# A change to a kernel

A Trainium2 kernel in raw Bass. Each change is traced through the code before it is run; then its result is given, and at the end why.

## The inputs

The reference program's inputs, by name, type and shape:

~~~text
x: float32 [64, 256, 256]
ctx_1024: float32 [64, 77, 256]
L0_attn_Wq: float32 [256, 256]
L0_attn_Wk: float32 [256, 256]
L0_attn_Wv: float32 [256, 256]
L0_xattn_wq: float32 [256, 256]
L0_xattn_bq: float32 [256]
L0_xattn_wk: float32 [256, 256]
L0_xattn_bk: float32 [256]
L0_xattn_wv: float32 [256, 256]
L0_xattn_bv: float32 [256]
L0_xattn_wo: float32 [256, 256]
L0_xattn_bo: float32 [256]
L0_ffn_w_gate: float32 [1024, 256]
L0_ffn_w_up: float32 [1024, 256]
L0_ffn_w_down: float32 [256, 1024]
L1_attn_qkv_w: float32 [768, 256]
L1_attn_qkv_b: float32 [768]
L1_attn_proj_w: float32 [256, 256]
L1_attn_proj_b: float32 [256]
L1_ffn_Wq: float32 [256, 256]
L1_ffn_bq: float32 [256]
L1_ffn_Wk: float32 [256, 256]
L1_ffn_bk: float32 [256]
L1_ffn_Wv: float32 [256, 256]
L1_ffn_bv: float32 [256]
L1_ffn_Wp: float32 [256, 256]
L1_ffn_bp: float32 [256]
L1_ffn_Wr: float32 [15, 256]
L1_ffn_br: float32 [15]
L1_ffn_Ws: float32 [2, 256]
L1_ffn_bs: float32 [2]
L1_ffn_temperature: float32 [16, 1, 1]
L1_ffn_query_embedding: float32 [16, 1, 16]
~~~

## The kernel

This version passes the check below. Parts that the changes do not touch are left out, as marked.

~~~python
from contextlib import ExitStack
import concourse.bass as bass
import numpy as np
from concourse import mybir
ALU = mybir.AluOpType
ACT = mybir.ActivationFunctionType
AX = mybir.AxisListType
F32 = mybir.dt.float32
BF16 = mybir.dt.bfloat16
P = 128
D = 256
S = 256
C = 77
H = 16
HD = D // H
FC = D // P
QT = S // P
# ... lines 18 to 31 left out
KEYS = {"A1": S, "A2": C, "A3": S, "A4": S}
# ... lines 33 to 78 left out
    p = [("core", att, s, p) for p in range(core_steps(att))]
# ... lines 80 to 82 left out
def after_core(att, s):
    steps = [("norm", att, s, 0), ("norm", att, s, 1)]
    if att == "A4":
        steps += [("oT", att, s), ("gate", att, s), ("oproj", att, s)]
    elif att != "A1":
        steps += [("oT", att, s), ("oproj", att, s)]
    return steps + [("ln", att, s)]
def mlp(s):
    f = ("F", s)
    return [("fq",) + f, ("xqT",) + f, ("gu",) + f + (0, 0), ("gu",) + f + (0, 1), ("hq",) + f + (0,),
            ("gu",) + f + (1, 0), ("gu",) + f + (1, 1), ("hT",) + f + (0,), ("hq",) + f + (1,),
            ("hT",) + f + (1,), ("down",) + f, ("ln",) + f]
def entry(phase, s):
    if phase == "A":
        return before_core("A1", s) + [("fetch", "A", s)] + core("A1", s) + after_core("A1", s) + [("store", "A1", s)]
    if phase == "B":
        q2, k2, v2, *rest2 = before_core("A2", s)
        return ([k2, v2, ("xT", "B", s), q2] + rest2 + core("A2", s) + after_core("A2", s) + mlp(s)
                + [("store", "F", s)])
    if phase == "C":
        return ([("xT", "C", s)] + before_core("A3", s) + [("fetch", "C", s)] + core("A3", s) + after_core("A3", s)
                + [("store", "A3", s), ("xT", "A3", s), ("dist", "A3", s), ("store", "D", s)])
    return ([("path", "E", s), ("expand", "E", s), ("ln", "E", s), ("xT", "E", s)] + before_core("A4", s) + core("A4", s)
            + after_core("A4", s) + [("store", "A4", s)])
def last_use(phase, s):
    return {"A": ("v", "A1", s), "B": ("norm", "A2", s, 0), "C": ("norm", "A3", s, 0),
            "D": ("expand", "E", s)}[phase]
ORDER = {
    "A": ("000031110002030102003011333211010111221201211312230221212210002023312202200133231233131322"
          "303133122203303333"),
    "B": ("303232331303231030120310322321303033312131331212320130213111122013221223021132020133002211"
          "03230210203310200012131202230101001022032012010101"),
    "C": ("230030000310101100102132100111311001031213121123302212122202011320222310333223332102032012"
          "130233231312023013313322302331002220103232013203101310"),
    "D": ("221203033331301300230103201333220332132301122131023220000213212232121101013312121211310210"
          "13210122310212003000130233102210100013001323323203"),
}
AHEAD = {"A": (8, 4, 1, 0), "B": (21, 21, 30, 32), "C": (13, 6, 7, 1), "D": (28, 33, 6, 14)}
def turn_of(phase, s):
    chain, cut, load = entry(phase, s), AHEAD[phase][s], ("load", phase, s)
    used = chain.index(last_use(phase, s))
    late = [load] + chain[cut:] if used < cut else chain[cut:used + 1] + [load] + chain[used + 1:]
    return late + chain[:cut]
def orders(phase):
    streams = range(STREAMS[phase])
    turns = [iter(turn_of(phase, s)) for s in streams]
    body = [next(turns[int(digit)]) for digit in ORDER[phase]]
    assert len(body) == sum(len(turn_of(phase, s)) for s in streams)
    ahead = {step for s in streams for step in entry(phase, s)[:AHEAD[phase][s]]}
    before = [("load", phase, s) for s in streams] + [step for step in body if step in ahead]
    after = [step for step in body if step not in ahead and step[0] != "load"]
# ... lines 134 to 143 stand in the diff
    return []
def signals(step):
    kind, att = step[0], step[1]
    if kind in ("load", "store", "fetch"):
        return []
    token_q = att in ("A3", "A4")
    queries, keys = ["q_rounded", "q_ready"], ["k_rounded", "k_ready"]
    return {
# ... lines 152 to 154 left out
        "rot": ["pool_step", "rotated", "dve_step", "k_rotated"] if att == "A3" else ["squared", "norms2"] + ["pool_step"] * 3
# ... lines 156 to 159 left out
        "shift": ["q_shifted"] * 2,
        "core": ["scores_ready", "probs_ready"] * 4,
        "pv": ["weighted"],
        "take": ["out_taken"],
# ... lines 164 to 170 stand in the diff
        "fq": ["dve_step"] * 8 + ["xq_ready"],
        "xqT": ["xqT_ready"],
        "gu": ["tanh_ready", "gated", "hid_ready"],
        "hq": ["dve_step"] * 6 + ["hq_ready"],
        "hT": ["hqT_ready"],
        "down": ["down_taken"],
        "dist": ["pool_step", "squares_ready", "dist_ready"],
        "path": ["dve_step", "path_ready"],
        "expand": ["x4_used"],
    }[kind]
def emptied_by(use):
    kind = use[0]
    if kind == "pv":
# ... lines 184 to 189 stand in the diff
    if kind == "gu":
        return "gated" if use[-1] == "gate" else "hid_ready"
    if kind == "q":
        return "q_tokens" if att in ("A3", "A4") else "q_ready"
    if kind == "k":
        return "q_tokens" if att == "A3" else "k_ready"
# ... lines 196 to 202 stand in the diff
        self.line = line
        self.at, self.total, self.bank, self.banks = {}, {x: 0 for x in SIGNALS}, {}, [0] * BANKS
        self.turn, self.freed, self.core_before, self.group, self.freed_by = [], {}, {}, {}, {}
        latest, seen_steps, in_bank, cores = {}, {}, [None] * BANKS, []
        uses = 0
        for n, step in enumerate(line):
# ... lines 209 to 212 left out
            for x in signals(step):
                self.total[x] += 1
                self.at[n, x, seen.get(x, 0)] = self.at[n, x, -1] = self.total[x]
                seen[x] = seen.get(x, 0) + 1
            for use in bank_uses(step):
                b = uses % BANKS
                uses += 1
                self.banks[b] += step[0] != "pv"
                self.bank[n, use] = (b, self.banks[b])
                self.freed[n, use] = in_bank[b]
                in_bank[b] = (n, use)
            if step[0] == "core":
                self.group[n] = len(cores) % GROUPS
                self.core_before[n] = cores[-1] if cores else None
                if len(cores) >= GROUPS:
                    _, att, s, p = line[cores[-GROUPS]]
                    self.freed_by[n] = ("pv", att, s, octet_of(att, p))
                cores.append(n)
def build(nc, nb, io, out):
    stack = ExitStack()
    with stack:
        def sem(name):
            return stack.enter_context(nc.semaphore(name))
        def sb(name, shape, dt=F32, where=stack):
            return where.enter_context(nc.sbuf_tensor(name, shape, dt))
# ... lines 238 to 243 left out
        x_loaded = [sem(f"x_loaded{s}") for s in range(STREAMS["A"])]
        ctx_loaded = [sem(f"ctx_loaded{s}") for s in range(STREAMS["C"])]
        tokens_stored = {p: [sem(f"tokens_stored_{p}{s}") for s in range(STREAMS[p])] for p in PASSES}
        dist_stored = [sem(f"dist_stored{s}") for s in range(STREAMS["C"])]
# ... lines 248 to 253 left out
        found_ready, turn_ready, answer_ready = sem("found_ready"), sem("turn_ready"), sem("answer_ready")
        pj = [stack.enter_context(nc.psum_tensor(f"pj{i}", [P, HALF], F32)) for i in range(BANKS)]
        st = [stack.enter_context(nc.psum_tensor(f"st{i}", [P, HALF], F32)) for i in range(4)]
        x_dram = {p: nc.dram_tensor(f"x_{p}_scratch", [nb, P, QT * D], F32, kind="Internal").ap() for p in "ABC"}
# ... lines 258 to 264 stand in the diff
        wg, wu = sb("wg", [P, FC, HID], BF16), sb("wu", [P, FC, HID], BF16)
        wd = sb("wd", [P, HC, D], BF16)
        wq_inv = sb("wq_inv", [P, 3])
        ones_b = sb("ones_b", [P, S], BF16)
        ident, ident_b = sb("ident", [P, P]), sb("ident_b", [P, P], BF16)
        mask = sb("mask", [P, 4])
        rope_cos, rope_sin = sb("rope_cos", [P, QT, HD]), sb("rope_sin", [P, QT, HD])
        neg_half = sb("neg_half", [P, S])
        ones = sb("ones", [P, S])
        power = sb("power", [P, QT * H])
        twice = sb("twice", [P, S])
        def mask_col(i, n=P):
            return mask[0:n, i:i + 1]
        with ExitStack() as setup:
            wf = [sb(f"wf{i}", [P, 2048], F32, setup) for i in range(3)]
            wt = sb("wt", [P, 2048], F32, setup)
            small = sb("setup_small", [P, 16], F32, setup)
# ... lines 282 to 289 stand in the diff
                      (ident[:], io["ident"]), (mask[:], io["mask"]),
                      (rope_cos[:].rearrange("p t d -> p (t d)"), io["rope_cos"]),
                      (rope_sin[:].rearrange("p t d -> p (t d)"), io["rope_sin"])]
            @block.sync
            def _(sp):
                for dst, src in loads:
                    sp.dma_start(dst, src).then_inc(consts_loaded, 16)
# ... lines 297 to 309 left out
            def _(act):
                act.wait_ge(consts_loaded, 16 * len(loads))
# ... lines 312 to 317 left out
            def _(dve):
# ... lines 319 to 325 left out
                link(dve.tensor_tensor_scan(twice[:], ones[:], wt[:, 0:S], -2.0, ALU.mult, ALU.add))
                dve.wait_ge(consts_loaded, 16 * len(loads))
                for i in range(3):
                    link(dve.tensor_reduce(small[:, i:i + 1], wf[i][:], AX.X, ALU.add,
# ... lines 330 to 334 left out
                for i, q in enumerate((wg, wu, wd)):
                    flat = q[:].rearrange("p a b -> p (a b)")
                    link(dve.tensor_scalar(wt[:], wf[i][:], small[:, 6 + i:7 + i], MAGIC, ALU.mult, ALU.add))
# ... lines 338 to 342 left out
                link(dve.tensor_tensor(temp_sp[:], spx[:, 3, :], spx[:, 2, :], ALU.add))
                link(dve.tensor_tensor(qe_sp[:], qe_sp[:], temp_sp[:].unsqueeze(2).to_broadcast([P, H, HD]),
                                       ALU.mult))
        class Tiles:
            def __init__(self, phase, where):
                def each(name, shape, dt=F32):
                    return [sb(f"{phase}{name}_{s}", shape, dt, where) for s in range(STREAMS[phase])]
                def views(of, pattern, **sizes):
                    return [t[:].rearrange(pattern, **sizes) for t in of]
# ... lines 352 to 358 stand in the diff
                keys, nt = KEYS[att], tiles_of(att)
                self.x0, self.x = each("x0", [P, QT, D]), each("x", [P, QT, D])
                self.ke = [each(f"k{e}", [P, FC, keys]) for e in range(2)]
                self.qe2 = each("q", [P, 2, FC, S])
                self.qe = [part(self.qe2, e) for e in range(2)]
                self.kb = each("kb", [P, FC, keys], BF16)
                self.qb = [each(f"qb{e}", [P, FC, S], BF16) for e in range(2)]
                self.vv = each("v", [P, nt, H, VW])
                self.mp = each("mp", [P, QT, FC, P])
                self.rc = each("rc", [P, QT, H])
                self.stats, self.mv = each("stats", [P, QT, 6]), each("mv", [P, QT, 2])
                self.ve, self.rstd = each("ve", [P, QT, 2]), each("rstd", [P, QT, 2])
                self.pr = [[sb(f"{phase}pr{i}_{g}", [P, QT, S], F32, where) for g in range(4)] for i in range(GROUPS)]
                if phase == "A":
                    self.x0T, self.outT, self.at = each("x0T", [P, FC, S]), each("outT", [P, H // 4, S]), each("at", [P, QT, D])
                    self.res = self.at
                else:
                    self.xT, self.res = each("xT", [P, FC, S]), each("res", [P, QT, D])
                if phase == "B":
                    self.outT, self.at, self.atT = each("outT", [P, H // 4, S]), each("at", [P, QT, D]), each("atT", [P, FC, S])
                    self.ctxT = each("ctxT", [P, FC, C])
                    self.xq, self.xqT = each("xq", [P, QT, D], BF16), each("xqT", [P, FC, S], BF16)
# ... lines 381 to 383 left out
                    self.xq_f = self.at
                    self.hqT = [t[:].rearrange("p g n -> p (g n)").bitcast(BF16).rearrange(
                        "p (t j n) -> p t j n", t=QT, j=HC) for t in self.outT]
                if phase in "CD":
                    self.qk, self.qr = each("qk", [P, 2, QT, D]), each("qr", [P, 2, QT, D])
                    self.outT = views(self.qk, "p i t d -> p (i t) d")
                    self.at, self.atT = part(self.qr, 0), part(self.qr, 1)
                if phase == "C":
                    self.ctxT, self.csq, self.dist = each("ctxT", [P, FC, C]), each("csq", [P, FC, C]), each("dist", [C, S])
                    self.xsq, self.r2, self.r3 = self.qe[0], self.res, self.ke[0]
                if phase == "D":
                    self.path, self.ctx = each("path", [C, S]), each("ctx", [C, D])
                    self.ends = each("ends", [C, 2])
                    self.sq = views(part(self.qk, 1), "p t (h d) -> p (t h) d", h=H)
                    self.nrm = each("nrm", [P, 2, QT, H])
                    self.lg, self.ex = each("lg", [P, QT, H + 1]), each("ex", [P, QT, H + 1])
                    self.top, self.gs = each("top", [P, QT, 8]), each("gs", [P, 16, QT])
        def segment(phase, tiles, line, base, where):
            counts = Counts(line)
            att, w, row, split = PASSES[phase][0], tiles.w, tiles.row, tiles.split
            x0, x, vv, kb, qb, mp, outT = tiles.x0, tiles.x, tiles.vv, tiles.kb, tiles.qb, tiles.mp, tiles.outT
            rc, at, res, stats, mv = tiles.rc, tiles.at, tiles.res, tiles.stats, tiles.mv
            ve, rstd, pr, ke, qe = tiles.ve, tiles.rstd, tiles.pr, tiles.ke, tiles.qe
            if phase == "A":
                x0T = tiles.x0T
            else:
                xT, atT = tiles.xT, tiles.atT
            if phase == "B":
                ctxT, xq, xqT, hq, qsc = tiles.ctxT, tiles.xq, tiles.xqT, tiles.hq, tiles.qsc
                th, hid, xq_f, hqT = tiles.th, tiles.hid, tiles.xq_f, tiles.hqT
            if phase in "CD":
                qk, qr = tiles.qk, tiles.qr
# ... lines 416 to 421 stand in the diff
            class Clock:
                def __init__(self, eng):
                    self.eng, self.n, self.step, self.turn, self.latest, self.seen = eng, None, None, None, {}, {}
# ... lines 425 to 427 left out
                def wait(self, name, step, nth=-1):
                    if step in self.latest:
                        self.eng.wait_ge(sems[name], base[name] + counts.at[self.latest[step], name, nth])
                def tell(self, ins, name, step):
                    n = self.seen.get(name, 0)
                    assert step == self.step and (self.n, name, n) in counts.at, (name, step, n)
                    self.seen[name] = n + 1
                    ins.then_inc(sems[name], 1)
                def link(self, ins, name):
                    n = self.seen.get(name, 0)
# ... lines 438 to 444 stand in the diff
                    self.eng.wait_ge(bank_full[b], base["bank"][b] + k)
                def wait_bank_free(self, use):
                    before = counts.freed[self.n, use]
# ... lines 448 to 453 stand in the diff
                    if self.turn > 0:
                        self.eng.wait_ge(semaphore, 16 * self.turn)
            def walk(eng, do):
# ... lines 457 to 462 left out
            def rotate(eng, dst, src, tmp, link, tell):
                dst, src, tmp = (t.rearrange("p t (h d) -> p t h d", h=H) for t in (dst, src, tmp))
                cos = rope_cos[:].unsqueeze(2).to_broadcast([P, QT, H, HD])
                sin = rope_sin[:].unsqueeze(2).to_broadcast([P, QT, H, HD])
                eng.tensor_tensor(dst, src, cos, ALU.mult)
                eng.tensor_tensor(tmp[:, :, :, 0::2], src[:, :, :, 1::2], sin[:, :, :, 0::2], ALU.mult)
                link(eng.tensor_tensor(tmp[:, :, :, 1::2], src[:, :, :, 0::2], sin[:, :, :, 1::2], ALU.mult))
                tell(eng.tensor_tensor(dst, dst, tmp, ALU.add))
            @block.sync
            def _(sp):
# ... lines 473 to 475 left out
                def do(ck, step):
                    kind, what, s = step[:3]
                    b = ck.turn * STREAMS[phase] + s
                    if kind == "load":
                        tokens = x0[s][:].rearrange("p a b -> p (a b)")
                        if phase == "A":
                            ck.wait("v_ready", ("v", "A1", s))
                            moves = [(x0T[s][:].rearrange("p a b -> p (a b)"), io["xT"])]
                        elif phase == "B":
                            ck.wait("base_ready", ("norm", "A2", s, 0))
                            moves = [(ctxT[s][:].rearrange("p a b -> p (a b)"), io["ctxT"]), (tokens, x_dram["A"])]
                        elif phase == "C":
                            ck.wait("base_ready", ("norm", "A3", s, 0))
                            moves = [(tokens, x_dram["B"])]
                        else:
                            ck.wait("x4_used", ("expand", "E", s))
                            moves = [(ctx[s][:], io["ctx"]), (tokens, x_dram["C"])]
                            for i in range(2):
                                part = turns_dram[b:b + 1, i:i + C] if isinstance(b, int) else turns_dram[bass.ds(b, 1), i:i + C]
                                sp.dma_start(ends[s][:, i:i + 1].unsqueeze(1), part.rearrange("o (p n) -> p o n", n=1)).then_inc(
                                    inputs_loaded[phase][s], 16)
                        for dst, src in moves:
                            sp.dma_start(dst.unsqueeze(1), one(src, b)).then_inc(inputs_loaded[phase][s], 16)
                    elif kind == "fetch" and what == "A":
                        ck.wait("x_used", ("norm", "A1", s, 1))
                        sp.dma_start(x0[s][:].rearrange("p a b -> p (a b)").unsqueeze(1),
                                     one(io["x"], b)).then_inc(x_loaded[s], 16)
                    elif kind == "fetch":
                        ck.wait("dist_ready", ("dist", "A3", s))
                        sp.dma_start(ctxT[s][:].rearrange("p a b -> p (a b)").unsqueeze(1),
                                     one(io["ctxT"], b)).then_inc(ctx_loaded[s], 16)
                    elif what == "D":
                        ck.wait("dist_ready", ("dist", "A3", s))
                        sp.dma_start(one(dist_dram, b), dist[s][:].unsqueeze(1)).then_inc(dist_stored[s], 16)
                    else:
                        ck.wait("x_ready", ("ln", what, s))
                        sp.dma_start(one(x_dram[phase], b),
                                     x[s][:].rearrange("p a b -> p (a b)").unsqueeze(1)).then_inc(
# ... lines 514 to 520 left out
            def _(pe):
# ... lines 522 to 550 left out
                def scores(ck, step):
# ... lines 552 to 555 left out
                    ck.wait("q_shifted", ("shift", att, s, c), nth=e)
                    heads = core_heads(att, p)
                    for i, (k, n) in enumerate(key_tiles(att)):
                        for bank, half, h in heads:
                            c, p0, e = place(h)
                            if i == 0 and half == 0 and counts.core_before[ck.n] is not None:
                                ck.wait("probs_ready", line[counts.core_before[ck.n]], nth=bank)
                            at = max(i, half) * S
# ... lines 564 to 567 left out
                def weighted_values(ck, step):
# ... lines 569 to 574 left out
                    for quad in (2 * octet, 2 * octet + 1):
                        for i, (k, n) in enumerate(tiles_):
                            for h in range(4 * quad, 4 * quad + 4):
                                r, at = 32 * (h % 4), quad % 2 * S
# ... lines 579 to 583 left out
                def do(ck, step):
                    kind, att, s = step[:3]
                    if kind in ("q", "k", "v"):
                        if att == "A1":
                            src = x0T[s]
                            if kind == "q":
                                loaded(ck, step, 1)
                        elif att == "A2" and kind != "q":
                            src = ctxT[s]
                            if kind == "k":
                                loaded(ck, step, 2)
                        else:
                            src = xT[s]
# ... lines 597 to 600 left out
                        if kind == "v" or att == "A3" or (att == "A4" and kind == "q"):
                            tiles = key_tiles(att) if kind != "q" else [(0, P), (P, P)]
# ... lines 603 to 611 left out
                    elif kind == "max":
# ... lines 613 to 620 left out
                        for hh in range(len(heads[0])):
                            for t in range(QT):
                                for i in range(2):
# ... lines 624 to 628 left out
                                    if (hh, t) == (len(heads[i]) - 1, QT - 1):
                                        ck.filled(ins, step + (i,))
                    elif kind == "shift":
# ... lines 632 to 636 left out
                        ck.filled(ins, step)
                    elif kind == "core":
                        scores(ck, step)
                    elif kind == "pv":
                        weighted_values(ck, step)
                    elif kind == "norm":
# ... lines 643 to 646 left out
                        for g in range(H // 4):
                            ins = pe.transpose(ck.bank(step)[:, g * P:(g + 1) * P], outT[s][:, g, t * P:(t + 1) * P],
                                               ident[:])
                        ck.filled(ins, step)
# ... lines 651 to 659 stand in the diff
                            turn(ck, step, x0[s][:], ident[:])
                        elif att == "C":
                            loaded(ck, step, 1)
                            turn(ck, step, x0[s][:], ident[:])
# ... lines 664 to 669 left out
                    elif kind == "gu":
# ... lines 671 to 673 left out
                        for name, wt_ in (("gate", wg), ("up", wu)):
                            use = step + (name,)
                            ck.wait_bank_free(use)
                            for f in range(FC):
                                ins = pe.matmul(ck.bank(use)[:], xqT[s][:, f, t * P:(t + 1) * P],
                                                wt_[:, f, half * HALF:(half + 1) * HALF],
                                                start=(f == 0), stop=(f == FC - 1))
                            ck.filled(ins, use)
                    elif kind == "hT":
# ... lines 683 to 688 left out
                        ck.filled(ins, step)
                    elif kind == "down":
# ... lines 691 to 696 left out
                        ck.filled(ins, step)
                    elif kind == "dist":
# ... lines 699 to 702 left out
                        for i, (lhs, rhs) in enumerate(((ctxT[s][:, 0, :], xT[s][:, 0, :]), (ctxT[s][:, 1, :], xT[s][:, 1, :]),
                                                        (neg_half[:, 0:C], xsq[s][:, 0, :]), (csq[s][:, 0, :], neg_half[:]))):
                            ins = pe.matmul(ck.bank(step)[0:C, 0:S], lhs, rhs, start=(i == 0), stop=(i == 3))
                        ck.filled(ins, step)
                    elif kind == "expand":
                        ck.wait("path_ready", ("path", "E", s))
                        ck.wait_bank_free(step)
                        for t in range(QT):
                            ins = pe.matmul(ck.bank(step)[:, t * D:(t + 1) * D], path[s][:, t * P:(t + 1) * P],
                                            ctx[s][:], start=True, stop=True)
# ... lines 713 to 725 stand in the diff
                def put_queries(ck, step, att):
                    s = step[2]
                    ck.wait_bank_full(step)
                    bank = ck.bank(step)[:].rearrange("p (c n) -> p c n", c=FC)
                    for dst, signal in ((qb, "q_rounded"), (qe, "q_ready")):
                        for e in range(2):
                            ins = act.activation(dst[e][s][:], bank, ACT.Copy, scale=mask_col(e))
                        ck.tell(ins, signal, step)
                def put_keys(ck, step, att):
# ... lines 735 to 737 left out
                    bank = ck.bank(step)[:].rearrange("p (c n) -> p c n", c=FC)
                    ck.tell(act.activation(kb[s][:, :, 0:n], bank[:, :, 0:n], ACT.Copy), "k_rounded", step)
# ... lines 740 to 743 left out
                def do(ck, step):
# ... lines 745 to 749 left out
                    elif kind == "core":
# ... lines 751 to 753 left out
                        for bank, half, h in core_heads(att, step[3])[-4:]:
                            ck.wait("scores_ready", step, nth=bank)
# ... lines 756 to 758 left out
                    elif kind == "take":
                        octet = step[3]
                        ck.wait("weighted", ("pv", att, s, octet))
                        ins = act.activation(outT[s][:, 2 * octet:2 * octet + 2].rearrange("p a b -> p (a b)"),
                                             ck.bank(("pv", att, s, octet))[:],
                                             ACT.Copy)
                        ck.tell(ins, "out_taken", step)
                    elif kind in ("xT", "oT"):
                        dst, name = (xT[s], "xT_ready") if kind == "xT" else (atT[s], "attnT_ready")
                        ck.wait_bank_full(step)
                        ins = act.activation(dst[:].rearrange("p a b -> p (a b)"), ck.bank(step)[:], ACT.Copy)
                        ck.tell(ins, name, step)
                    elif kind == "xqT":
                        ck.wait_bank_full(step)
                        ins = act.activation(xqT[s][:].rearrange("p a b -> p (a b)"),
                                             ck.bank(step)[:].bitcast(BF16)[:, 0:FC * S], ACT.Copy)
                        ck.tell(ins, "xqT_ready", step)
                    elif kind == "gu":
                        t, half = step[3:]
                        use = step + ("gate",)
                        ck.wait_bank_full(use)
                        ins = act.activation(th[s][:, half, :], ck.bank(use)[:], ACT.Tanh, scale=qsc[s][:, t, 4:5])
                        ck.tell(ins, "tanh_ready", step)
                    elif kind == "hT":
                        t = step[3]
                        ck.wait_bank_full(step)
                        ins = act.activation(hqT[s][:, t].rearrange("p a b -> p (a b)"),
# ... lines 786 to 791 stand in the diff
                    else:
                        return
                walk(act, do)
            @block.gpsimd
            def _(pool):
                def link(ck, ins):
                    ck.link(ins, "pool_step")
                def do(ck, step):
# ... lines 800 to 804 left out
                    elif kind == "rot" and att == "A4":
                        ck.wait("q_tokens", ("q", att, s))
                        src = qk[s][:, 0].rearrange("p t (h d) -> p (t h) d", h=H)
                        dst = qr[s][:, 0].rearrange("p t (h d) -> p (t h) d", h=H)
                        ck.tell(pool.tensor_tensor(sq[s][:], src, src, ALU.mult), "squared", step)
# ... lines 810 to 812 left out
                        link(ck, pool.tensor_tensor(nrm[s][:, 0], nrm[s][:, 1],
                                                    temp_sp[:].unsqueeze(1).to_broadcast([P, QT, H]), ALU.mult))
                        link(ck, pool.tensor_tensor(
                            dst, src, nrm[s][:, 0].rearrange("p t h -> p (t h)").unsqueeze(2)
                            .to_broadcast([P, QT * H, HD]), ALU.mult))
                        qr4 = qr[s][:, 0].rearrange("p t (h d) -> p t (h d)", h=H)
                        emb = qe_sp[:].rearrange("p h d -> p (h d)").unsqueeze(1).to_broadcast([P, QT, D])
                        ck.tell(pool.tensor_tensor(qr4, qr4, emb, ALU.add), "rotated", step)
# ... lines 821 to 828 left out
                        ck.tell(pool.tensor_tensor(res[s][:], (x if att == "A4" else x0)[s][:], bias, ALU.add),
                                "base_ready", step)
# ... lines 831 to 853 left out
            def _(dve):
                def link(ck, ins):
                    ck.link(ins, "dve_step")
                def do(ck, step):
# ... lines 858 to 873 left out
                    elif kind == "v":
                        ck.wait_bank_full(step)
                        tiles = key_tiles(att)
                        n, nt = tiles[0][1], len(tiles)
                        src = ck.bank(step)[0:n, 0:nt * D].rearrange("p (t h d) -> p t h d", t=nt, h=H)
# ... lines 879 to 885 left out
                    elif kind == "max":
                        for i, heads in enumerate(max_heads(att, step[3])):
# ... lines 888 to 891 left out
                            src = ck.bank(step + (i,))[:].rearrange("p (h t n) -> p t h n", h=m, t=QT)[:, :, :, 0:KEYS[att]]
                            ins = dve.tensor_reduce(dst, src, AX.X, ALU.max, negate=True)
                            ck.tell(ins, "max_done", step)
                    elif kind == "shift":
                        ck.wait_bank_full(step)
                        ck.wait("q_ready", ("q" if att in ("A1", "A2") else "qT", att, s))
                        for e in range(2):
                            queries = qe[e][s][:, step[3], :]
                            ins = dve.scalar_tensor_tensor(out=queries, in0=ck.bank(step)[:, 0:S], scalar=mask_col(2 + e),
                                                           in1=queries, op0=ALU.mult, op1=ALU.add)
                            ck.tell(ins, "q_shifted", step)
                    elif kind == "norm":
# ... lines 904 to 907 left out
                        o = ck.bank(step)[:].rearrange("p (h w) -> p h w", h=H)
                        link(ck, dve.reciprocal(rc[s][:, t, :].unsqueeze(2), o[:, :, HD:HD + 1]))
                        ins = dve.tensor_tensor(at[s][:, t].rearrange("p (h d) -> p h d", h=H), o[:, :, 0:HD],
                                                rc[s][:, t, :].unsqueeze(2).to_broadcast([P, H, HD]), ALU.mult)
                        ck.tell(ins, "normed", step)
                        if att == "A1" and t == 1:
                            dve.wait_ge(x_loaded[s], 16 * (ck.turn + 1))
# ... lines 915 to 928 stand in the diff
                        dve.wait_ge(inputs_loaded[phase][s], 16 * 4 * (ck.turn + 1))
                        link(ck, dve.tensor_scalar(path[s][:], twice[0:C, :], ends[s][:, 1:2], None, ALU.is_le))
                        ck.tell(dve.scalar_tensor_tensor(out=path[s][:], in0=twice[0:C, :], scalar=ends[s][:, 0:1],
                                                         in1=path[s][:], op0=ALU.is_ge, op1=ALU.mult), "path_ready", step)
                    elif kind == "expand":
                        ck.wait_bank_full(step)
                        ck.wait("x_ready", ("ln", "A4", s))
                        ins = dve.tensor_tensor(res[s][:], ck.bank(step)[:].rearrange("p (t d) -> p t d", t=QT),
                                                x0[s][:], ALU.add)
                        ck.tell(ins, "x4_used", step)
                    elif kind == "down":
                        ck.wait_bank_full(step)
                        bank = ck.bank(step)[:].rearrange("p (t d) -> p t d", t=QT)
                        for t in range(QT):
                            ins = dve.scalar_tensor_tensor(out=res[s][:, t], in0=bank[:, t], scalar=qsc[s][:, t, 10:11],
                                                           in1=x[s][:, t], op0=ALU.mult, op1=ALU.add)
                        ck.tell(ins, "down_taken", step)
                        ck.wait("down_taken", step)
                    elif kind == "ln":
                        if att == "A1":
                            ck.wait("x_used", ("norm", att, s, 1))
                        if att == "E":
                            ck.wait("x4_used", ("expand", att, s))
                        if att in ("A2", "A3", "A4"):
                            ck.wait("proj_taken", ("oproj", att, s))
                        for t in range(QT):
                            ins = dve.bn_stats(stats[s][:, t, :], res[s][:, t, :])
# ... lines 956 to 976 left out
                    elif kind == "gu":
# ... lines 978 to 982 left out
                        ins = dve.scalar_tensor_tensor(out=hid[s][:, half], in0=th[s][:, half], scalar=1.0,
                                                       in1=ck.bank(g)[:], op0=ALU.add, op1=ALU.mult)
# ... lines 985 to 989 left out
                    elif kind == "hq":
                        t = step[3]
                        q = qsc[s][:, t]
                        ck.wait("hid_ready", ("gu", att, s, t, 1))
# ... lines 994 to 1000 left out
                        link(ck, dve.tensor_scalar(flat, flat, q[:, 11:12], MAGIC, ALU.mult, ALU.add))
# ... lines 1002 to 1005 left out
                    elif kind == "dist":
                        ck.wait_bank_full(step)
                        ck.stored(dist_stored[s])
# ... lines 1009 to 1019 stand in the diff
                        link(ck, dve.tensor_reduce(gs[s][:, 1, :].unsqueeze(2), lg[s][:, :, nr:H + 1], AX.X, ALU.max))
                        dve.tensor_tensor(lg[s][:, :, 0:nr], lg[s][:, :, 0:nr],
                                          gs[s][:, 0, :].unsqueeze(2).to_broadcast([P, QT, nr]), ALU.subtract)
                        ck.tell(dve.tensor_tensor(lg[s][:, :, nr:H + 1], lg[s][:, :, nr:H + 1],
                                                    gs[s][:, 1, :].unsqueeze(2).to_broadcast([P, QT, 2]), ALU.subtract),
                                  "logits_ready", step)
                        ck.wait("exps_ready", step)
# ... lines 1027 to 1029 left out
                        dve.tensor_reduce(gs[s][:, 2, :].unsqueeze(2), ex[s][:, :, 0:nr], AX.X, ALU.add)
                        link(ck, dve.tensor_reduce(gs[s][:, 3, :].unsqueeze(2), ex[s][:, :, nr:H + 1], AX.X, ALU.add))
                        dve.tensor_reduce(gs[s][:, 4, :].unsqueeze(2), top[s][:, :, 0:ROUTED], AX.X, ALU.add)
                        dve.reciprocal(gs[s][:, 5, :], gs[s][:, 2, :])
                        link(ck, dve.reciprocal(gs[s][:, 6, :], gs[s][:, 3, :]))
                        e0, e1 = (ex[s][:, :, nr + i:nr + i + 1].rearrange("p t o -> p (t o)") for i in range(2))
                        dve.tensor_tensor(gs[s][:, 7, :], e0, gs[s][:, 6, :], ALU.mult)
                        dve.tensor_tensor(gs[s][:, 8, :], e1, gs[s][:, 6, :], ALU.mult)
                        link(ck, dve.tensor_tensor(gs[s][:, 9, :], gs[s][:, 4, :], gs[s][:, 5, :], ALU.mult))
                        dve.tensor_tensor(gs[s][:, 10, :], gs[s][:, 7, :], gs[s][:, 8, :], ALU.add)
                        link(ck, dve.tensor_tensor(gs[s][:, 11, :], gs[s][:, 8, :], gs[s][:, 9, :], ALU.mult))
                        dve.tensor_scalar(gs[s][:, 12, :], gs[s][:, 11, :], 2.0 * ROUTED, None, ALU.mult)
                        link(ck, dve.tensor_tensor(gs[s][:, 13, :], gs[s][:, 7, :], gs[s][:, 10, :], ALU.mult))
                        link(ck, dve.tensor_scalar(gs[s][:, 14, :], gs[s][:, 13, :], 2.0, None, ALU.mult))
                        link(ck, dve.tensor_tensor(gs[s][:, 15, :], gs[s][:, 14, :], gs[s][:, 12, :], ALU.add))
# ... lines 1045 to 1052 left out
        def run(phase):
            before, body, after, ahead = orders(phase)
            line = before + body * (nb // STREAMS[phase] - 1) + after
            with ExitStack() as where:
                tiles = Tiles(phase, where)
                with nc.Block() as fixed:
                    @fixed.sync
                    def _(sp):
# ... lines 1061 to 1066 stand in the diff
                        sp.wait_ge(weights_loaded, weights[0])
                    @fixed.vector
                    def _(dve):
                        for s in range(STREAMS[phase]):
                            dve.memset(tiles.mp[s][:], 0.0)
                            dve.memset(tiles.vv[s][:, :, :, HD:HD + 1], 1.0)
                            dve.memset(tiles.vv[s][:, :, :, HD + 1:VW], 0.0)
                        if tiles.split:
                            dve.wait_ge(weights_loaded, weights[0])
                        for n, out3 in tiles.split.items():
                            high, low, rest = (tiles.split_part[i][:] for i in range(3))
                            link_split(dve, dve.tensor_copy(high, tiles.row[n][:]))
                            link_split(dve, dve.tensor_tensor(rest, tiles.row[n][:], high, ALU.subtract))
                            link_split(dve, dve.tensor_scalar(out3[:], high, ident[:, 0:1], None, ALU.mult))
                            for i in (1, 2):
                                link_split(dve, dve.tensor_copy(low, rest))
                                link_split(dve, dve.tensor_tensor(rest, rest, low, ALU.subtract))
                                link_split(dve, dve.scalar_tensor_tensor(out=out3[:], in0=low, scalar=ident[:, i:i + 1],
                                                                         in1=out3[:], op0=ALU.mult, op1=ALU.add))
                counts = Counts(line)
                with ExitStack() as blocks:
                    segment(phase, tiles, line, base, blocks)
# ... lines 1089 to 1091 left out
        run("A")
        run("B")
        run("C")
        with ExitStack() as where:
# ... lines 1096 to 1121 left out
            def _(act):
# ... lines 1123 to 1129 left out
                for t in range(SLOTS):
                    if t > 0:
                        act.wait_ge(row_ready, t)
                    act.activation(cost[nb:P, t + 1, 0:1], cost[0:nb, t, W:W + 1], ACT.Copy).then_inc(seam_ready, 1)
                    if t + PART < SLOTS:
                        root(t + PART)
                for t in reversed(range(1, SLOTS)):
                    act.wait_ge(turn_ready, SLOTS - t)
                    act.activation(found[0:nb, W:W + 1], turn[nb:P, t:t + 1], ACT.Copy).then_inc(answer_ready, 1)
# ... lines 1139 to 1146 left out
            def _(dve):
# ... lines 1148 to 1156 left out
                for t in range(SLOTS):
# ... lines 1158 to 1162 left out
                    dve.tensor_tensor_scan(here[:, 1:W + 1], low, here[:, 1:W + 1], here[:, 0:1],
                                           ALU.min, ALU.add).then_inc(row_ready, 1)
# ... lines 1165 to 1205 left out
    g.update(w_gate=chunked(a["L0_ffn_w_gate"].T), w_up=chunked(a["L0_ffn_w_up"].T),
             w_down=chunked(a["L0_ffn_w_down"].T))
    g.update(A2_bq=a["L0_xattn_bq"], A2_bk=a["L0_xattn_bk"], A4_bk=a["L1_ffn_bk"], A2_bv=a["L0_xattn_bv"], A2_bo=a["L0_xattn_bo"], A3_bq=qkv_b[0:D], A3_bk=qkv_b[D:2 * D],
             A3_bv=qkv_b[2 * D:3 * D], A3_bo=a["L1_attn_proj_b"], A4_bq=a["L1_ffn_bq"], A4_bv=a["L1_ffn_bv"],
             A4_bo=a["L1_ffn_bp"])
# ... lines 1211 to 1224 left out
def program(nc, arrays, square, nb):
    io = {n: nc.dram_tensor(f"in_{n}", v.shape, mybir.dt.from_np(v.dtype), kind="ExternalInput").ap()
# ... lines 1227 to 1240 left out
~~~

## The check

Each version is built for the chip and then run in the instruction-level simulator with its race detector on. The run must end, and the outputs must be finite and agree with the reference within bounds. A version can fail by a data race, a semaphore race, a deadlock, NaN or inf, wrong values, a read of memory that it has not written, or a refusal by the build. The simulator fills memory that was never written with NaN and refuses most reads of bytes that still belong to an earlier tile.

## Change 1, to the kernel above

~~~diff
--- before.py
+++ after.py
@@ -134,10 +134,12 @@
     return before, body, after, ahead
 def bank_uses(step):
     kind = step[0]
+    if step[:2] == ("oproj", "A4"):
+        return []
     if kind in ("q", "k", "v", "qT", "kT", "shift", "xT", "oT", "oproj", "xqT", "hT", "down",
-                "norm", "dist", "expand", "gate", "pv"):
+                "norm", "dist", "expand", "pv"):
         return [step]
-    if kind == "max":
+    if kind == "max" or kind == "gate":
         return [step + (0,), step + (1,)]
     if kind == "gu":
         return [step + ("gate",), step + ("up",)]
@@ -164,7 +166,7 @@
         "norm": ["dve_step", "normed"] + ["x_used"] * (att == "A1" and step[-1] == 1)
         + ["base_ready"] * (att != "A1" and step[-1] == 0),
         "oT": ["attnT_ready"],
-        "gate": ["logits_taken", "dve_step", "logits_ready", "exps_ready"] + ["dve_step"] * 7,
+        "gate": ["proj_copied"] * 2 + ["logits_taken"] * 2 + ["dve_step", "logits_ready", "exps_ready"] + ["dve_step"] * 7,
         "oproj": ["proj_taken"],
         "ln": ["dve_step", "var_ready", "pool_step", "pool_step", "x_ready"],
         "xT": ["xT_ready"],
@@ -184,6 +186,8 @@
         return "out_taken", ("take",) + use[1:], -1
     if kind == "max":
         return "max_done", use[:-1], use[-1]
+    if kind == "gate":
+        return "proj_copied", use[:-1], use[-1]
     return emptied_name(use), use[:-1] if kind == "gu" else use, -1
 def emptied_name(use):
     kind, att = use[0], use[1]
@@ -196,7 +200,7 @@
     return {"v": "v_ready", "qT": "q_ready", "kT": "k_ready", "shift": "q_shifted", "xT": "xT_ready",
             "norm": "normed", "oT": "attnT_ready", "oproj": "proj_taken", "xqT": "xqT_ready",
             "hT": "hqT_ready", "down": "down_taken", "dist": "dist_ready", "expand": "x4_used",
-            "gate": "logits_taken"}[kind]
+            }[kind]
 SIGNALS = sorted({x for p in PASSES for step in entry(p, 0) for x in signals(step)})
 class Counts:
     def __init__(self, line):
@@ -258,7 +262,6 @@
         x_dram["D"] = out
         dist_dram = nc.dram_tensor("dist_scratch", [nb, C, S], F32, kind="Internal").ap()
         turns_dram = nc.dram_tensor("turns_scratch", [nb, SLOTS], F32, kind="Internal").ap()
-        gate_w = sb("gate_w", [P, FC, H + 1])
         gate_b = sb("gate_b", [P, H + 1])
         temp_sp = sb("temp_sp", [P, H])
         qe_sp = sb("qe_sp", [P, H, HD])
@@ -282,8 +285,7 @@
             spx = sb("spx", [P, 4, H], F32, setup)
             block = setup.enter_context(nc.Block())
             loads = [(wf[0][:], io["w_gate"]), (wf[1][:], io["w_up"]), (wf[2][:], io["w_down"])]
-            loads += [(gate_w[:].rearrange("p a b -> p (a b)"), io["gate_w"]),
-                      (gate_b[:], io["gate_b"][None, :].partition_broadcast(P).rearrange("p o d -> p (o d)")),
+            loads += [(gate_b[:], io["gate_b"][None, :].partition_broadcast(P).rearrange("p o d -> p (o d)")),
                       (temp_sp[:], io["temperature"][None, :].partition_broadcast(P).rearrange("p o d -> p (o d)")),
                       (qe_sp[:].rearrange("p h d -> p (h d)"),
                        io["query_embedding"][None, :].partition_broadcast(P).rearrange("p o d -> p (o d)")),
@@ -352,7 +354,8 @@
                 def part(of, i):
                     return [t[:, i] for t in of]
                 att = PASSES[phase][0]
-                self.w = {n: sb(n, [P, FC, D], F32, where) for n in io["square_weights"] if n.startswith(att)}
+                self.w = {n: sb(n, [P, FC, D], F32, where) for n in io["square_weights"] if n.startswith(att) and n != "A4_wo"}
+                self.proj_gate = sb("proj_gate", [P, FC, D + H + 1], F32, where) if phase == "D" else None
                 self.row = {n: sb(n, [P, D], F32, where) for n in ALL_BIASES if n.startswith(att)}
                 self.split = {n: sb(n + "_split", [P, D], BF16, where) for n in SPLIT_BIASES if n.startswith(att)}
                 self.split_part = [sb(f"{phase}split{i}", [P, D], BF16 if i < 2 else F32, where) for i in range(3)] if self.split else []
@@ -416,6 +419,7 @@
             if phase == "C":
                 ctxT, csq, xsq, dist, r2, r3 = tiles.ctxT, tiles.csq, tiles.xsq, tiles.dist, tiles.r2, tiles.r3
             if phase == "D":
+                proj_gate = tiles.proj_gate
                 path, ctx, ends, sq, nrm = tiles.path, tiles.ctx, tiles.ends, tiles.sq, tiles.nrm
                 lg, ex, top, gs = tiles.lg, tiles.ex, tiles.top, tiles.gs
             block = where.enter_context(nc.Block())
@@ -438,7 +442,7 @@
                     self.tell(ins, name, self.step)
                     self.wait(name, self.step, nth=n)
                 def bank(self, use):
-                    step = use[:-1] if use[0] in ("gu", "max") else use
+                    step = use[:-1] if use[0] in ("gu", "max", "gate") else use
                     return pj[counts.bank[self.latest[step], use][0]]
                 def wait_bank_full(self, use):
                     b, k = counts.bank[self.n, use]
@@ -448,6 +452,8 @@
                     if before is not None:
                         name, step, nth = emptied_by(before[1])
                         self.wait(name, step, nth)
+                        if step[0] == "gate":
+                            self.wait("logits_taken", step, nth)
                 def filled(self, ins, use):
                     ins.then_inc(bank_full[counts.bank[self.n, use][0]], 1)
                 def stored(self, semaphore):
@@ -651,9 +657,8 @@
                     elif kind == "oT":
                         ck.wait("normed", ("norm", att, s, 1))
                         turn(ck, step, at[s][:], ident[:])
-                    elif kind == "oproj":
-                        if att != "A4":
-                            ck.wait("attnT_ready", ("oT", att, s))
+                    elif kind == "oproj" and att != "A4":
+                        ck.wait("attnT_ready", ("oT", att, s))
                         tokens(ck, step, w[f"{att}_wo"], atT[s], [(0, P), (P, P)])
                     elif kind == "xT":
                         if att == "B":
@@ -713,13 +718,12 @@
                         ck.filled(ins, step)
                     elif kind == "gate":
                         ck.wait("attnT_ready", ("oT", att, s))
-                        ck.wait_bank_free(step)
                         for t in range(QT):
+                            ck.wait_bank_free(step + (t,))
                             for f in range(FC):
-                                ins = pe.matmul(ck.bank(step)[:, t * (H + 1):(t + 1) * (H + 1)],
-                                                atT[s][:, f, t * P:(t + 1) * P], gate_w[:, f, :],
-                                                start=(f == 0), stop=(f == FC - 1))
-                        ck.filled(ins, step)
+                                ins = pe.matmul(ck.bank(step + (t,))[:, 0:D + H + 1], atT[s][:, f, t * P:(t + 1) * P],
+                                                proj_gate[:, f, :], start=(f == 0), stop=(f == FC - 1))
+                            ck.filled(ins, step + (t,))
                 walk(pe, do)
             @block.scalar
             def _(act):
@@ -786,6 +790,9 @@
                                              ck.bank(step)[:].bitcast(BF16), ACT.Copy)
                         ck.tell(ins, "hqT_ready", step)
                     elif kind == "gate":
+                        for t in range(QT):
+                            ck.wait_bank_full(step + (t,))
+                            ck.tell(act.activation(at[s][:, t], ck.bank(step + (t,))[:, 0:D], ACT.Copy), "proj_copied", step)
                         ck.wait("logits_ready", step)
                         ins = act.activation(ex[s][:], lg[s][:], ACT.Exp)
                         ck.tell(ins, "exps_ready", step)
@@ -915,14 +922,15 @@
                             ck.wait("normed", step)
                             ck.tell(dve.tensor_tensor(res[s][:], x0[s][:], at[s][:], ALU.add), "x_used", step)
                     elif kind == "oproj":
-                        ck.wait_bank_full(step)
-                        bank = ck.bank(step)[:].rearrange("p (t d) -> p t d", t=QT)
                         ck.wait("base_ready", ("norm", att, s, 0))
                         if att == "A4":
+                            ck.wait("proj_copied", ("gate", att, s))
                             for t in range(QT):
-                                ins = dve.scalar_tensor_tensor(out=res[s][:, t], in0=bank[:, t], scalar=gs[s][:, 15, t:t + 1],
+                                ins = dve.scalar_tensor_tensor(out=res[s][:, t], in0=at[s][:, t], scalar=gs[s][:, 15, t:t + 1],
                                                                in1=res[s][:, t], op0=ALU.mult, op1=ALU.add)
                         else:
+                            ck.wait_bank_full(step)
+                            bank = ck.bank(step)[:].rearrange("p (t d) -> p t d", t=QT)
                             ins = dve.tensor_tensor(res[s][:], bank, res[s][:], ALU.add)
                         ck.tell(ins, "proj_taken", step)
                     elif kind == "path":
@@ -1009,11 +1017,10 @@
                         ins = dve.tensor_scalar(dist[s][:], ck.bank(step)[0:C, 0:S], -2.0, 0.0, ALU.mult, ALU.max)
                         ck.tell(ins, "dist_ready", step)
                     elif kind == "gate":
-                        ck.wait_bank_full(step)
-                        src = ck.bank(step)[:, 0:QT * (H + 1)].rearrange("p (t n) -> p t n", t=QT)
-                        ins = (dve.tensor_tensor(lg[s][:], src, gate_b[:].unsqueeze(1).to_broadcast([P, QT, H + 1]),
-                                                 ALU.add))
-                        ck.tell(ins, "logits_taken", step)
+                        for t in range(QT):
+                            ck.wait_bank_full(step + (t,))
+                            ck.tell(dve.tensor_tensor(lg[s][:, t, :], ck.bank(step + (t,))[:, D:D + H + 1], gate_b[:], ALU.add),
+                                    "logits_taken", step)
                         ck.wait("logits_taken", step)
                         nr = H - 1
                         dve.tensor_reduce(gs[s][:, 0, :].unsqueeze(2), lg[s][:, :, 0:nr], AX.X, ALU.max)
@@ -1061,6 +1068,9 @@
                         loads = [(t[:].rearrange("p a b -> p (a b)"), io[n]) for n, t in tiles.w.items()]
                         loads += [(t[:], io[n][None, :].partition_broadcast(P).rearrange("p o d -> p (o d)"))
                                   for n, t in tiles.row.items()]
+                        if phase == "D":
+                            loads += [(tiles.proj_gate[:, :, 0:D], io["A4_wo"].rearrange("p (a b) -> p a b", a=FC)),
+                                      (tiles.proj_gate[:, :, D:D + H + 1], io["gate_w"].rearrange("p (a b) -> p a b", a=FC))]
                         for dst, src in loads:
                             sp.dma_start(dst, src).then_inc(weights_loaded, 16)
                         weights[0] += 16 * len(loads)
~~~

### Trace

1. The diff in order.
- `bank_uses`: oproj of A4 takes no `pj` bank; gate takes two, `step + (0,)` and `step + (1,)`.
- `signals`: gate gains `proj_copied` twice, and `logits_taken` goes from one to two.
- `emptied_by` and `emptied_name`: a gate bank is named by `proj_copied`, nth = t.
- `gate_w` and its setup load go; `A4_wo` leaves `tiles.w`; `proj_gate` [P, FC, 273] is added in phase D.
- `bank` strips the index of a gate use; `wait_bank_free` adds a wait on `logits_taken`.
- PE: oproj skips A4; gate runs 273-column matmuls into two banks.
- ACT: gate copies columns 0:256 of each bank into `at`.
- DVE: oproj of A4 reads `at`; gate reads columns 256:273 of each bank.
- Weight loads: two DMAs fill `proj_gate`.

2. Do the weights exist before PE reads them? Both `proj_gate` slices, 0:256 and 256:273, are written by DMAs appended to `loads` before the loop, and `weights[0] += 16 * len(loads)` counts them. SP then executes `sp.wait_ge(weights_loaded, weights[0])` inside the fixed block, ahead of the segment. Each source has the right size: `A4_wo` is FC x 256 and `gate_w` is FC x 17 per partition, as their former destinations were. The setup wait uses `16 * len(loads)`, so one load fewer is consistent.

3. Space: 136 bytes of `gate_w` and 2048 of `A4_wo` go, 2 x 273 x 4 = 2184 come. The growth is zero.

4. Is the matmul legal? The output is 273 fp32 = 1092 bytes in a 2048-byte bank, below 512 columns. For each t, f=0 has start and f=1 has stop, and each t has its own bank, so no group clears another's bits. Stationary `atT[s][:, f, t*P:(t+1)*P]` is 128 by 128.

5. Do the counts agree? `tell` on ACT runs for t=0 and t=1, keys (n, "proj_copied", 0) and (…, 1); DVE likewise for `logits_taken`. `signals` lists two of each. DVE's `ck.wait("logits_taken", step)` takes nth=-1, the second. One `bank_full` increment follows each t, and `Counts.banks` adds one per use. The seven `dve_step` entries after the exps and the one before are unchanged. `SIGNALS` is derived from `signals`, so `proj_copied` enters it. Turn lengths stay equal because no step was added or dropped, and `ORDER` still fits.

6. Can PE refill a gate bank too early? The next user calls `wait_bank_free`, which gets `("proj_copied", ("gate","A4",s), t)` and, since `step[0] == "gate"`, also waits for `logits_taken` nth t. Both readers of the bank have finished. For kind gu, `use[0]` is "gu", so its trailing "gate" does not enter the new branch.

7. Is `at` free when ACT writes it? In phase D it is `part(self.qr, 0)`, earlier read by the qT path and by PE's oT transposes. ACT itself waited for oT's full bank before writing `atT`, and gate's matmul follows that. The transposes have therefore read `at`. The two norm writes precede oT by `normed`. WAR closes there.

8. Could Pool's `rot` of the next turn overwrite `at` before DVE's oproj reads it? `rot` waits for `q_tokens`; those come from q on `xT`, from ln E, from expand. Next turn's expand on DVE waits `x_ready` of ln A4, and that ln waits `proj_taken` of oproj. Oproj in turn waited `proj_copied`. The new, longer life of `at` is covered.

9. Does DVE's oproj read completed data? `ck.wait("proj_copied", ("gate", att, s))` has nth=-1, the second copy; ACT completes its queue in order. `gs[:, 15]` is behind a `link`. The operands are SBUF fp32, legal. PE's skipped oproj matches no later printed branch and takes no bank, so no `bank_full` count is left owing.

10. Is there a deadlock? PE fills t=0, then t=1, waiting for `attnT_ready` and for earlier uses of each bank. ACT needs full banks, then `logits_ready`; DVE needs full banks, then `exps_ready` after giving `logits_ready`. ACT's copies do not depend on DVE, and DVE's adds do not depend on ACT. No cycle appears.

11. What orders the two readers of one bank? ACT: `ck.wait_bank_full(step + (t,))` then a Copy of columns 0:256. DVE: `ck.wait_bank_full(step + (t,))` then an add reading columns 256:273. Take s=0, t=0, bank b, fill k: both engines wait for the same `bank_full[b] >= k`, and both are released by the same increment of PE's f=1 matmul. Neither waits for `proj_copied` or `logits_taken` of the other before its read. ACT's 256 columns take about 213 ns of streaming alone, and DVE's short read can start within that span. For t=1 the same holds in the next bank. The last turn is no different.

12. Does it matter that the columns are disjoint and both accesses are reads? The Trainium skill's PSUM page says that no: ScalarE-read with VectorE-read on one bank and quadrant raises the collision error, even for disjoint columns, and returns wrong data. Both use all 128 partitions, hence all four quadrants. Before the change DVE alone read the gate bank, and in the other printed shared-bank user, gu, the signals are staged as `tanh_ready` then `gated`.

13. Weighing. Weights, counts, bank release, `at`'s lifetime and the absence of a cycle all close. The one open place is the unordered pair of reads of the gate banks by ACT and DVE, present on every gate step and released by a single increment. Whether the detector treats read against read as a conflict is the remaining doubt. The forecast is a PSUM bank conflict between ACT's copy and DVE's logits add.

Verdict before the run: it fails with a data race (chance of passing: 24 in 100).

### Result

The version failed with a data race.

~~~text
PsumBankConflict: PSUM bank conflict (core 0): Activation READ(pj3) and the earlier DVE READ(pj3) both use PSUM bank 3, partitions 0-31, and nothing orders them: the earlier instruction is DVE instruction #8676 and engine Activation is only synchronized with DVE instructions through #8669.
Prior Instruction I-91606 : DVE TensorTensor wait:S[bank_full3]>=1343 out=[dt.float32@Dlg_1_set:[[34, 128], [1, 17]]] in=[dt.float32@pj3_set+256:[[512, 128], [1, 17]], dt.float32@gate_b_set:[[17, 128], [1, 17]]] op=AluOpType.add  update:S[logits_taken]++1
Current Instruction I-85785 : ACT Activation wait:S[bank_full3]>=1343 out=[dt.float32@Dqr_1_set:[[1024, 128], [1, 256]]] in=[dt.float32@pj3_set:[[512, 128], [1, 256]], 0, 1, 0] func=ActivationFunctionType.Copy  update:S[proj_copied]++1
~~~

## Trying a fix

Step 11 names this fault: on pj3, DVE's add (#8676) and ACT's copy both wait only for `bank_full3` >= 1343, while ACT knows DVE through #8669. Each copy must wait for that t's `logits_taken`, which DVE posts without needing ACT; the release then follows both reads.

~~~diff
--- before.py
+++ after.py
@@ -793,4 +793,5 @@
                         for t in range(QT):
                             ck.wait_bank_full(step + (t,))
+                            ck.wait("logits_taken", step, nth=t)
                             ck.tell(act.activation(at[s][:, t], ck.bank(step + (t,))[:, 0:D], ACT.Copy), "proj_copied", step)
                         ck.wait("logits_ready", step)
~~~

The added wait puts every ACT copy after DVE's add on the same bank, for both values of t. No signal is added, so every count stands. DVE's adds need only PE's fills, so no cycle arises, and the later `logits_taken` increment follows the counted one on DVE. The remaining risk is a second fault that the conflict hid, perhaps on `at` in left-out lines; it looks small. Chance of passing: 88 in 100.

The patched version passed the check.

The pass confirms that the added wait removes the conflict, with no second fault behind it in the simulator; the patched version was not run on a chip. The patch cures the fault, since each copy now follows the add on its bank. The copy need not be the one that waits, as the try has it: DVE's add waiting for that t's `proj_copied` would order the same two reads; that was not tried. It gives up the overlap of those two reads. The `logits_taken` wait in `wait_bank_free` becomes redundant, because `proj_copied` for t now implies it.

## Why change 1 failed

The rule is in the Trainium skill's PSUM page: accesses by two engines have to be kept apart by bank and quadrant, not by address, reads against reads included. Before the change these lines were safe because DVE alone read the gate bank.

A chip would be harmed if the reads overlap: that page measures such a pair as a collision that raises an error and mostly returns wrong data. This kernel on a chip: not run.

The trace in hindsight. The forecast was right, and by the real cause. Step 11 decided it and step 12 supplied the rule. Recounted: 136 + 2048 = 2184 = 2 x 273 x 4 bytes, 273 x 4 = 1092 bytes of a bank, and 256 x 0.833 is about 213 ns. The result settles the doubt in step 13, since the checker does count read against read. Step 12's remark that gu is staged rests on the order of names in `signals`, because part of gu's DVE code is left out; nothing in the verdict depends on it. Steps 6 and 8, on bank release and the life of `at`, are not tested by the first message; the patched version passes with both as the change wrote them.

To carry over. When a change packs two results into one PSUM bank, in the same 32-partition quadrant, and gives them to ScalarE and VectorE, check that one engine's read is ordered after the other's, directly or through a third engine; a shared wait on the matmul and disjoint columns do not order them.
